# A change to a kernel

A Trainium2 kernel in raw Bass. Each change is traced through the code before it is run; then its result is given, and at the end why.

## The inputs

From the reference program:

~~~python
kernel_name = 'mk_gnn_preln_d4_gnn_r16_1c521f'
~~~

The reference program's inputs, by name, type and shape:

~~~text
x: float32 [3125, 256]
src: int32 [103125]
dst: int32 [103125]
edge_attr_18: float32 [103125, 18]
edge_attr_64: float32 [103125, 64]
edge_type_8: int32 [103125]
edge_weight: float32 [103125]
L0_gnn_Wqkv: float32 [256, 512]
L0_gnn_bqkv: float32 [512]
L0_gnn_Wk_rpe: float32 [18, 128]
L0_gnn_bk_rpe: float32 [128]
L0_gnn_Wq_rpe: float32 [18, 128]
L0_gnn_bq_rpe: float32 [128]
L1_gnn_Wq: float32 [256, 256]
L1_gnn_bq: float32 [256]
L1_gnn_Wk: float32 [256, 256]
L1_gnn_bk: float32 [256]
L1_gnn_Wv: float32 [256, 256]
L1_gnn_bv: float32 [256]
L1_gnn_We: float32 [64, 32]
L1_gnn_be: float32 [32]
L1_gnn_Wo: float32 [256, 256]
L1_gnn_bo: float32 [256]
L1_gnn_ln1_g: float32 [256]
L1_gnn_ln1_b: float32 [256]
L1_gnn_ln2_g: float32 [256]
L1_gnn_ln2_b: float32 [256]
L1_gnn_W1: float32 [256, 1024]
L1_gnn_b1: float32 [1024]
L1_gnn_W2: float32 [1024, 256]
L1_gnn_b2: float32 [256]
L1_gnn_alpha: float32 [1]
L1_gnn_beta: float32 [1]
L2_gnn_weight: float32 [8, 256, 256]
L2_gnn_gamma: float32 [256]
L2_gnn_beta: float32 [256]
L3_gnn_W: float32 [256, 256]
L3_gnn_attn_l: float32 [4, 64]
L3_gnn_attn_r: float32 [4, 64]
L3_gnn_bias: float32 [256]
~~~

## The kernel

This version passes the check below. Parts that the changes do not touch are left out, as marked.

~~~python
from contextlib import ExitStack, contextmanager
import concourse.bass as bass
from concourse import mybir
F32 = mybir.dt.float32
BF16 = mybir.dt.bfloat16
I32 = mybir.dt.int32
ALU = mybir.AluOpType
ACT = mybir.ActivationFunctionType
AX_X = mybir.AxisListType.X
P = 128
N, DIM, E = 3125, 256, 103125
BN = P - 2
NB = -(-N // BN)
NR = NB * BN
LAST = N - (NB - 1) * BN
G = 8
# ... lines 17 to 22 left out
PAIRS = G // 2
# ... lines 24 to 34 left out
GROUP = 5
MOST_HEADS = 16
GROUPS = NB // GROUP
# ... lines 38 to 45 left out
        self.kind, self.heads, self.order = kind, heads, order
        self.q_width, self.koff = q_width, koff
        self.msg_width = DIM + heads
        self.out_width = DIM + 2 * heads
# ... lines 50 to 83 left out
    for ident in (C.ident, C.ident_b):
# ... lines 85 to 134 left out
def make_conts(dve, O, step):
    dve.tensor_tensor(O.seg_prev[:], O.seg_prev[:], O.seg_head[:], ALU.is_equal).then_inc(step, 1)
    dve.wait_ge(step, 1)
    dve.tensor_tensor(O.cont_key[:], O.seg_prev[:], O.seg_head[:], ALU.mult).then_inc(step, 1)
# ... lines 139 to 141 left out
def sort_all(nc, C, A, x, by_src, by_dst, projected, kv0, q0, acc0, w_attr, attr_weights):
    ps = C.psum
# ... lines 144 to 149 left out
    H = projected.shape[1]
# ... lines 151 to 155 left out
    def at(j, b):
        return lambda k, o: j * (ROUND * k) + (b * k + o)
# ... lines 158 to 176 left out
    with phase(nc, "sort") as ph:
# ... lines 178 to 209 left out
        earlier = ph.sbuf("earlier", [P, 2, P], BF16)
# ... lines 211 to 303 left out
        def block_sums(pe, done):
            pe.wait_ge(starts_ready, 3 * done + 3)
            pe.transpose(ps[:, LAYOUT, 440:440 + NB], hist[:], C.ident[0:NB, 0:NB]).then_inc(sums, 1)
# ... lines 307 to 420 left out
        def scatter(K, attr_dram, words, beside, counts, done, prior):
# ... lines 422 to 516 left out
            def vector(dve):
# ... lines 518 to 521 left out
                def positions(j, b, d):
                    n, u, pair = at(j, b), b % 2, slice(2 * d, 2 * d + 2)
# ... lines 524 to 556 left out
            def tensor(pe):
# ... lines 558 to 585 left out
                def body(j, b, ahead, tail):
                    n, u = at(j, b), b % 2
                    pe.wait_ge(turned_copied, n(2, 2))
                    for d in range(PAIRS):
                        pe.wait_ge(table_ready, n(PAIRS, d + 1))
# ... lines 591 to 608 left out
                pe.wait_ge(table_ready, PAIRS * ISTEPS + 1)
# ... lines 610 to 620 left out
        class FirstPass:
# ... lines 622 to 629 left out
            def sync(sp, j, b, tail):
                if not opening(j, b, ROUND):
                    sp.wait_ge(feat_turned, at(j, b)(1, 1) - ROUND)
                if not tail:
                    sp.dma_start(feat[:, b], rows_main(feat_dram)[:, bass.ds(at(j, b)(G, 0), G), :]).then_inc(feat_in[b], 16)
# ... lines 635 to 697 left out
            def stage(act, j, b):
                act.wait_ge(feat_made, at(j, b)(1, 1))
                act.wait_ge(feat_stored[b % 2], turn_of(j, b) * 16)
                act.copy(feat_out[:, b % 2], ps[:, SPARE, 0:HALF * 2 * H].rearrange("p (c w) -> p c w", c=G)).then_inc(feat_staged, 1)
            @classmethod
            def scalar(cls, act, j, b, d, tail):
# ... lines 704 to 719 left out
                if d == 3:
                    act.wait_ge(feat_turned, at(j, b)(1, 1))
                    act.copy(feat_t[:, b % 2], ps[:, SPARE, :].rearrange("p (i e) -> p i e", i=HALF)).then_inc(feat_taken, 1)
# ... lines 723 to 739 left out
        heads_in = ph.sem("heads_in")
        conts_step = ph.sem("conts_step")
        conts_out = ph.sem("conts_out")
        conts_in = ph.sem("conts_in")
        class SecondPass:
# ... lines 745 to 757 left out
            def store(sp, j):
                sp.wait_ge(qkv_staged, j * 2 + 2)
                sp.sem_inc(stores_begun, 1)
                sp.dma_start(kv0[bass.ds(j * BN, BN), :], kv_row[0:BN, :]).then_inc(kv_stored, 16)
            @classmethod
            def sync(cls, sp, j, b, tail):
# ... lines 764 to 769 left out
                if (j, b) == (6, 2):
                    sp.wait_ge(conts_step, 2)
# ... lines 772 to 783 left out
            def vector(dve, j, b, tail):
                if tail:
                    return
                if (j, b) == (4, 2):
                    dve.wait_ge(heads_in, 16 * 5)
# ... lines 789 to 842 left out
            def scalar(act, j, b, d, tail):
# ... lines 844 to 852 left out
                if b == 2 and d == 1:
                    act.wait_ge(cur_turned, j + 1)
                    act.copy(cur_t[:], ps[:, SPARE, 0:2 * P].rearrange("p (k e) -> p k e", k=2)).then_inc(cur_copied, 1)
# ... lines 856 to 892 left out
def make_constants(nc, ctx):
    def sb(name, shape, dt=F32):
        return ctx.enter_context(nc.sbuf_tensor(name, shape, dt))
    C = Consts()
    C.psum = ctx.enter_context(nc.psum_tensor("banks", [P, 8, 512], F32))
    C.ident, C.ident_b = sb("ident", [P, P]), sb("ident_b", [P, P], BF16)
    C.lower, C.upper = sb("lower", [P, P]), sb("upper", [P, P])
    C.ones, C.to_next = sb("ones", [P, P]), sb("to_next", [P, P])
    C.zeros_b = sb("zeros_b", [P, P], BF16)
    C.iota, C.iota_i, C.iota_b = sb("iota", [P, P]), sb("iota_i", [P, P], I32), sb("iota_b", [P, P], BF16)
    C.columns, C.minus_p = sb("columns", [P, 2, P]), sb("minus_p", [P, 1])
    C.far_blank = sb("far_blank", [P, DIM + 2 * MOST_HEADS])
    C.far_blanked = nc.alloc_semaphore("far_blanked")
# ... lines 906 to 909 left out
    O = Order(label, attrs, width, **words)
    O.rec = nc.dram_tensor(f"{label}_records", (EP, width), F32, kind="Internal").ap()
    O.has_edges = sb("has_edges", [P, NB])
    O.duo_block = sb("duo_block", [1, STEPS], I32)
    O.cont_key, O.cont_all = sb("cont_key", [P, TB]), sb("cont_all", [P, TB * P])
    O.seg_prev, O.seg_head = sb("seg_prev", [P, TB]), sb("seg_head", [P, TB])
    O.conts = nc.dram_tensor(f"{label}_conts", (TB * P,), F32, kind="Internal").ap()
    O.blank = sb("blank", [P, G, width])
    O.blanked = nc.alloc_semaphore(f"{label}_blanked")
    return O
def blocks_of(eng, O, j, b, bufs):
    word = eng.value_load(O.duo_block[0:1, bass.ds(j * bufs + b, 1)])
    return [((word >> (5 * m)) & 31).with_bounds(min_val=0, max_val=NB - 1) for m in range(PAIRS)]
def edge_layer(nc, C, L, label, tab, q, acc, w_attr=None, beside=None):
    kind, H, O, koff = L.kind, L.heads, L.order, L.koff
    MW, OW, ps = L.msg_width, L.out_width, C.psum
    word0 = 0 if kind < 3 else O.attrs
    RW = O.width - word0
    seg, lo, idx = (O.words[w] - word0 for w in ("seg", "lo", "idx"))
    HG = G * H
    dh = DIM // H
    QW = L.q_width
    DU = {0: 2, 1: PAIRS, 3: 1}[kind]
    HOT = F32 if kind < 3 else BF16
    BANKS = (1, 2, 5)
    HALF_BANKS = (1, 3)
    LO_BANKS = {0: (5, 5), 1: (3, 3), 3: (3, 2)}[kind]
    SEG_BANK = {1: 0, 3: 5}.get(kind)
    SCORE_AT = (0, 2 * P) if kind == 0 else (4, P)
    EXP_AT = 3 * P if kind == 0 else 2 * P
    UNROLL = 12
    LOAD = 4
    ENDS = 96
    HELD = 4
    ROUNDS = -(-STEPS // UNROLL)
    FINAL = STEPS - (ROUNDS - 1) * UNROLL
    def at(j, b):
        return lambda k, o: j * (UNROLL * k) + (b * k + o)
    def size(j):
        return FINAL if isinstance(j, int) and j == ROUNDS - 1 else UNROLL
    def first_steps(j, b, n):
        return isinstance(j, int) and j * UNROLL + b < n
    def before(j, b, lag):
        if b >= lag:
            return j, b - lag
        return None if isinstance(j, int) and j == 0 else (j - 1, UNROLL + b - lag)
    def after(j, b, lead):
        if b + lead < size(j):
            return j, b + lead
        return None if isinstance(j, int) and j == ROUNDS - 1 else (j + 1, b + lead - UNROLL)
    def turn_of(j, b):
        return j * (UNROLL // BUFS) + b // BUFS
    def steps(eng, body):
        for j in repeated(eng, ROUNDS - 1):
            for b in range(UNROLL):
                body(j, b)
        for b in range(FINAL):
            body(ROUNDS - 1, b)
    def drained(body):
        for b in range(FINAL, FINAL + 3):
            body(ROUNDS - 1, b)
    def lagging(j, b, lag):
        if b < size(j):
            return before(j, b, lag)
        return (j, b - lag) if b - lag < FINAL else None
    with phase(nc, label) as ph:
        rec = ph.sbuf("rec", [P, UNROLL, G, RW])
        reci = rec[:].bitcast(I32)
        kv = ph.sbuf("kv", [P, BUFS, G, koff + OW])
        hot = ph.sbuf("hot", [P, 2, G, P])
        hot_t = ph.sbuf("hot_t", [P, 2, G, P], HOT)
        apart = ph.sbuf("apart", [P, G, P], BF16)
        off = ph.sbuf("off", [P, G, P], BF16)
        lo_b = ph.sbuf("lo_b", [P, G], BF16)
# ... lines 984 to 986 left out
        pen = ph.sbuf("pen", [HG, 3, P + 1])
        run_max = ph.sbuf("run_max", [HG, P])
        seg_max = ph.sbuf("seg_max", [HG, P])
        last_max = ph.sbuf("last_max", [HG, P])
        below = ph.sbuf("below", [HG, P])
        expo = ph.sbuf("expo", [HG, P])
        score = ph.sbuf("score", [P, G, H])
        score_raw = ph.sbuf("score_raw", [P, G, H])
        pair_sums = ph.sbuf("pair_sums", [P, HELD, PAIRS, OW])
# ... lines 996 to 1002 left out
        heads_in = ph.sem("heads_in")
        conts_step = ph.sem("conts_step")
        conts_out = ph.sem("conts_out")
        conts_in = ph.sem("conts_in")
        rec_in = [ph.sem(f"rec_in{i}") for i in range(UNROLL // LOAD)]
# ... lines 1008 to 1024 left out
        exp_turned = ph.sem("exp_turned")
        tail_copied = ph.sem("tail_copied")
# ... lines 1027 to 1031 left out
        summed = ph.sem("summed")
        sums_copied = ph.sem("sums_copied")
        ends_out = ph.sem("ends_out")
        added = ph.sem("added")
# ... lines 1036 to 1041 left out
        with ph.block() as block:
            @block.sync
            def _(sp):
                records = O.rec.rearrange("(t p) w -> p t w", p=P)
                def body(j, b):
# ... lines 1047 to 1049 left out
                    if not first_steps(j, b, UNROLL):
                        sp.wait_ge(score_done, at(j, b)(1, some) - UNROLL)
                    sp.dma_start(rec[:, b:b + some].rearrange("p s c w -> p (s c) w"),
                                 records[:, bass.ds(j * (UNROLL * G) + b * G, some * G), word0:O.width]).then_inc(rec_in[b // LOAD], 16)
# ... lines 1054 to 1056 left out
                    if beside and (j, b) == (3, 0):
                        sp.wait_ge(conts_step, 2)
# ... lines 1059 to 1067 left out
            def _(pool):
                def body(j, b):
                    r = b % BUFS
                    pool.wait_ge(rec_in[b // LOAD], j * 16 + 16)
                    for c in range(G):
                        if c % 4 == 0:
                            if not first_steps(j, b, BUFS):
                                pool.wait_ge(summed, at(j, b)(PAIRS, c // 2 + 2) - BUFS * PAIRS)
# ... lines 1076 to 1081 left out
            def _(pe):
# ... lines 1083 to 1096 left out
                def front(j, b):
# ... lines 1098 to 1101 left out
                    if kind == 0:
                        pe.wait_ge(attrs_copied, n(1, 0))
                        if not first_steps(j, b, 3):
                            pe.wait_ge(below_done, n(1, 1) - 3)
                            pe.wait_ge(tail_copied, n(1, 1) - 3)
# ... lines 1107 to 1112 left out
                    if kind == 1 and not first_steps(j, b, 3):
                        pe.wait_ge(tail_copied, n(1, 1) - 3)
                    pe.matmul(ps[0:HG, SEG_BANK, 0:P], seg_wide[:].rearrange("p g h -> p (g h)"), C.to_next[:],
                              start=True, stop=True).then_inc(front_turned, 1)
                def turn_seg(j, b):
                    n = at(j, b)
                    pe.wait_ge(front_copied, n(1, 0))
                    if not first_steps(j, b, 4):
                        pe.wait_ge(sums_copied, n(PAIRS, 1) - 3 * PAIRS)
                    pe.matmul(ps[0:HG, 6, OW:OW + P], seg_wide[:].rearrange("p g h -> p (g h)"), C.to_next[:],
                              start=True, stop=True).then_inc(seg_turned, 1)
                def expand_half(j, b, h):
                    n = at(j, b)
                    blocks = blocks_of(pe, O, j, b, UNROLL)
# ... lines 1127 to 1135 left out
                    for i in range(2):
                        rows = q[:, bass.ds(blocks[2 * h + i], 1), :].rearrange("p o w -> p (o w)")
                        for c in range(2):
                            last = pe.matmul(ps[:, first + i, 2 * QW * c + QW:2 * QW * c + 2 * QW], hot_t[:, b % 2, 4 * h + 2 * i + c, :], rows,
                                             start=False, stop=(c == 1), skip_group_check=True)
                    last.then_inc(at_edges, 1)
                def expand(j, b, pairs):
                    n = at(j, b)
                    blocks = blocks_of(pe, O, j, b, UNROLL)
                    if kind == 3:
                        pe.wait_ge(hot_t_ready, n(2, 2))
                        pe.wait_ge(edges_used, n(1, 0))
                        for c in range(G):
                            last = pe.matmul(ps[:, 1, 3 * H * c:3 * H * c + 3 * H], hot_t[:, b % 2, c, :],
                                             q_parts[:, bass.ds(blocks[c // 2], 1)].rearrange("p o i h -> p (o i h)"), start=True, stop=True)
                        last.then_inc(at_edges, 1)
                        return
                    for m in pairs:
                        bank = BANKS[(PAIRS * b + m) % 3]
                        out = ps[:, bank, :].rearrange("p (c w) -> p c w", c=2)
                        rows = q[:, bass.ds(blocks[m], 1), :].rearrange("p o w -> p (o w)")
                        if not (isinstance(j, int) and j == 0 and PAIRS * b + m < 3):
                            pe.wait_ge(edges_used, n(PAIRS, m) - 2)
                        pe.wait_ge(hot_t_ready, n(2, m // 2 + 1))
                        for c in range(2):
                            last = pe.matmul(out[:, c, :], hot_t[:, b % 2, 2 * m + c, :], rows, start=True, stop=True,
                                             skip_group_check=True)
                        last.then_inc(at_edges, 1)
                def turn_scores(j, b):
                    n = at(j, b)
                    pe.wait_ge(score_done, n(1, 1))
# ... lines 1167 to 1169 left out
                    if not first_steps(j, b, 1):
                        pe.wait_ge(below_done, n(1, 0))
                        if kind == 0:
                            pe.wait_ge(tail_copied, n(1, 0))
                    pe.sem_inc(turns_begun, 1)
                    bank, c0 = SCORE_AT
                    pe.transpose(ps[0:HG, bank, c0:c0 + P], score[:].rearrange("p g h -> p (g h)"), C.ident[:]).then_inc(score_turned, 1)
                def turn_back(j, b):
                    n = at(j, b)
                    pe.wait_ge(exp_done, n(1, 1))
                    pe.wait_ge(max_kept, n(1, 1))
                    ahead = after(j, b, 2)
                    if ahead and kind == 1:
                        pe.wait_ge(front_copied, at(*ahead)(1, 1))
                    if not first_steps(j, b, 1):
                        pe.wait_ge(tail_copied, n(1, 0))
                    if kind == 0 and not first_steps(j, b, 1):
                        pe.wait_ge(sums_copied, n(PAIRS, 2) - PAIRS)
                    pe.sem_inc(turns_begun, 1)
                    pe.transpose(ps[:, 0, EXP_AT:EXP_AT + HG], expo[:], C.ident[0:HG, 0:HG])
                    bank, c0 = (7, OW) if kind == 0 else (0, EXP_AT + HG)
                    pe.transpose(ps[:, bank, c0:c0 + HG], last_max[:], C.ident[0:HG, 0:HG]).then_inc(exp_turned, 1)
                def sums(j, b, h):
                    n = at(j, b)
                    if h == 0:
                        pe.wait_ge(hot_ready, n(1, 1))
                    pe.wait_ge(msg_done, n(2, h + 1))
                    newer, newest = after(j, b, 1), after(j, b, 3)
                    for m in (2 * h, 2 * h + 1):
                        if kind == 0 and m == 2 and newest:
                            pe.wait_ge(front_copied, n(1, 1) + 3)
                        if kind == 0 and m == 3 and newer:
                            pe.wait_ge(tail_copied, n(1, 1) + 1)
                        if not (first_steps(j, b, 1) and m < 2):
                            pe.wait_ge(sums_copied, n(PAIRS, m) - 1)
                        for c in (2 * m, 2 * m + 1):
                            last = pe.matmul(ps[:, 6 + m % 2, 0:OW], hot[:, b % 2, c, :], kv[:, b % BUFS, c, koff:koff + OW],
                                             start=(c % 2 == 0), stop=(kind != 1 and c % 2 == 1))
                        if kind != 1:
                            last.then_inc(summed, 1)
                def with_past(j, b, m):
                    n = at(j, b)
                    block = blocks_of(pe, O, j, b, UNROLL)[m]
                    if not (first_steps(j, b, 1) and m == 0):
                        pe.wait_ge(acc_kept, n(PAIRS, m))
                    pe.matmul(ps[:, 6 + m % 2, 0:OW], C.ident[0:BN, :],
                              acc[0:BN, bass.ds(block, 1), :].rearrange("p o w -> p (o w)"), start=False, stop=True).then_inc(summed, 1)
# ... lines 1217 to 1226 left out
                def body(j, b):
                    inside = b < size(j)
                    older, oldest = lagging(j, b, 1), lagging(j, b, 2)
# ... lines 1230 to 1258 left out
                def body_by_halves(j, b):
                    inside = b < size(j)
                    older, oldest = lagging(j, b, 1), lagging(j, b, 2)
# ... lines 1262 to 1279 left out
                def body_by_heads(j, b):
                    inside = b < size(j)
                    older, oldest = lagging(j, b, 1), lagging(j, b, 2)
# ... lines 1283 to 1291 left out
                    if older:
                        if oldest:
                            pe.wait_ge(msg_done, at(*oldest)(2, 2))
# ... lines 1295 to 1304 left out
            def _(act):
                ends_rows = C.ends[0:T, 0:OW].rearrange("(i q) w -> q i w", q=2)
                def columns(j, b):
                    act.wait_ge(rec_in[b // LOAD], j * 16 + 16)
                    act.copy(lo_b[:], rec[:, b, :, lo])
                    act.copy(seg_wide[:], rec[:, b, :, seg:seg + 1].to_broadcast([P, G, H])).then_inc(cols_ready, 1)
# ... lines 1311 to 1321 left out
                def front(j, b):
                    n = at(j, b)
                    act.wait_ge(front_turned, n(1, 1))
                    if kind == 0:
                        if not first_steps(j, b, 2):
                            act.wait_ge(at_edges, n(DU, 0) - DU)
                        act.copy(attr_t[:, b % 2], ps[0:K, 0, 0:2 * P].rearrange("k (h e) -> k h e", h=2)).then_inc(attrs_copied, 1)
# ... lines 1329 to 1331 left out
                    act.mul(pen[:, b % 3, 1:P], ps[0:HG, SEG_BANK, 1:P], BIG).then_inc(front_copied, 1)
                def penalties(j, b):
# ... lines 1334 to 1337 left out
                    act.mul(pen[:, b % 3, 1:P], ps[0:HG, 6, OW + 1:OW + P], BIG).then_inc(front_copied, 1)
                def one_hot(j, b, between=None):
# ... lines 1340 to 1346 left out
                    if not first_steps(j, b, 2):
                        act.wait_ge(summed, n(PAIRS, 0) - PAIRS)
                    act.wait_ge(off_ready, n(1, 1))
                    act.activation(hot[:, b % 2], off[:], ACT.Relu, bias=1.0, scale=-1.0).then_inc(hot_ready, 1)
                def exponentials(j, b):
                    act.wait_ge(below_done, at(j, b)(1, 1))
                    act.activation(expo[:], below[:], ACT.Exp).then_inc(exp_done, 1)
                def tails(j, b):
                    act.wait_ge(exp_turned, at(j, b)(1, 1))
                    if kind == 0:
                        r = b % BUFS
                        act.copy(kv[:, r, :, koff + DIM:koff + MW], ps[:, 0, EXP_AT:EXP_AT + HG].rearrange("p (c h) -> p c h", c=G))
                        act.copy(kv[:, r, :, koff + MW:koff + OW], ps[:, 7, OW:OW + HG].rearrange("p (c h) -> p c h", c=G)
                                 ).then_inc(tail_copied, 1)
                        return
                    act.copy(kv[:, b % BUFS, :, koff + DIM:koff + OW].rearrange("p c (i h) -> p i c h", i=2),
                             ps[:, 0, 2 * P:2 * P + 2 * HG].rearrange("p (i c h) -> p i c h", i=2, c=G)).then_inc(tail_copied, 1)
                def move_sums(j, b, pairs):
                    n = at(j, b)
                    if 0 in pairs and b % HELD == 0:
                        act.wait_ge(ends_out, j * (UNROLL // HELD * 16) + b // HELD * 16)
                    blocks = blocks_of(act, O, j, b, UNROLL) if kind == 1 else None
                    for m in pairs:
                        act.wait_ge(summed, n(PAIRS, m + 1))
                        if kind == 1:
                            act.copy(acc[:, bass.ds(blocks[m], 1), :].rearrange("p o w -> p (o w)"), ps[:, 6 + m % 2, 0:OW]
                                     ).then_inc(acc_kept, 1)
                            act.copy(pair_sums[ENDS:P, b % HELD, m, :], ps[ENDS:P, 6 + m % 2, 0:OW]).then_inc(sums_copied, 1)
                            continue
                        if not first_steps(j, b, 1):
                            act.wait_ge(added, n(PAIRS, m) - (PAIRS - 1))
                        act.copy(pair_sums[:, b % HELD, m, :], ps[:, 6 + m % 2, 0:OW]).then_inc(sums_copied, 1)
                    if PAIRS - 1 in pairs and (b % HELD == HELD - 1 or b == size(j) - 1):
                        held = b % HELD + 1
                        act.wait_ge(sums_copied, n(PAIRS, PAIRS))
                        act.dma_start(ends_rows[:, bass.ds(at(j, b + 1 - held)(PAIRS, 0), held * PAIRS), :],
                                      pair_sums[BN:P, 0:held].rearrange("p s m w -> p (s m) w")).then_inc(ends_out, 16)
# ... lines 1384 to 1393 left out
                def body(j, b):
                    inside = b < size(j)
                    older, oldest = lagging(j, b, 1), lagging(j, b, 2)
# ... lines 1397 to 1428 left out
                act.wait_ge(ends_out, -(-STEPS // HELD) * 16)
            @block.vector
            def _(dve):
# ... lines 1432 to 1446 left out
                def tie(j, b):
                    n = at(j, b)
                    dve.tensor_tensor(tied[:], rec[:, b, :, seg], O.cont_all[:, bass.ds(n(G, 0), G)], ALU.is_equal).then_inc(placed, 1)
                def place(j, b):
                    n = at(j, b)
                    if not first_steps(j, b, 2):
                        dve.wait_ge(off_ready, n(1, 0) - 1)
                    dve.wait_ge(placed, n(2, 1))
                    dve.scalar_tensor_tensor(out=column[:, b % 2, :], in0=tied[:], scalar=float(BN), in1=rec[:, b, :, lo],
                                             op0=ALU.mult, op1=ALU.max).then_inc(placed, 1)
                def scan(j, b, beside):
                    n = at(j, b)
                    behind = pen[:, b % 3]
                    dve.wait_ge(score_turned, n(1, 1))
                    dve.wait_ge(front_copied, n(1, 1))
                    bank, c0 = SCORE_AT
                    sc_t = ps[0:HG, bank, c0:c0 + P]
                    dve.tensor_tensor_scan(run_max[:], behind[:, 0:P], sc_t, -BIG, ALU.add, ALU.max).then_inc(scanned, 1)
                    if beside:
                        tie(*beside)
                    dve.wait_ge(scanned, n(2, 1))
                    dve.tensor_tensor_scan(seg_max[:, ::-1], behind[:, 1:P + 1][:, ::-1], run_max[:, ::-1], -BIG,
                                           ALU.add, ALU.max).then_inc(scanned, 1)
                    if beside:
                        place(*beside)
                    dve.wait_ge(scanned, n(2, 2))
                    dve.wait_ge(exp_turned, n(1, 0))
                    dve.tensor_tensor(below[:], sc_t, seg_max[:], ALU.subtract).then_inc(below_done, 1)
                    dve.scalar_tensor_tensor(out=last_max[:], in0=behind[:, 1:P + 1], scalar=0.0, in1=seg_max[:],
                                             op0=ALU.is_lt, op1=ALU.mult).then_inc(max_kept, 1)
                def add_sums(j, b, blocks, m):
                    n = at(j, b)
                    dve.wait_ge(sums_copied, n(PAIRS, m + 1))
                    if not (first_steps(j, b, 1) and m == 0):
                        dve.wait_ge(added, n(PAIRS, m))
                    rows = acc[:, bass.ds(blocks[m], 1), :].rearrange("p o w -> p (o w)")
                    dve.tensor_tensor(rows, pair_sums[:, b % HELD, m, :], rows, ALU.add).then_inc(added, 1)
                def weigh(j, b, h):
                    if h == 0:
                        dve.wait_ge(tail_copied, at(j, b)(1, 1))
                    t, r = slice(4 * h, 4 * h + 4), b % BUFS
                    v4 = kv[:, r, t, koff:koff + DIM].rearrange("p c (h d) -> p c h d", h=H)
                    exps = kv[:, r, t, koff + DIM:koff + MW]
                    if kind == 3:
                        exps = ps[:, 0, 2 * P:2 * P + HG].rearrange("p (c h) -> p c h", h=H)[:, t]
                    dve.tensor_tensor(v4, v4, bc(exps, dh), ALU.mult).then_inc(msg_done, 1)
                def bank_of(b, m):
                    return ps[:, BANKS[(PAIRS * b + m) % 3], :].rearrange("p (c w) -> p c w", c=2)
                def half_of(h):
                    first = HALF_BANKS[h]
                    return ps[:, first:first + 2, :].rearrange("p k (c w) -> p (k c) w", c=2)
                def key_half(j, b, h):
                    n, r = at(j, b), b % BUFS
                    if kind == 3 and h == 0:
                        dve.wait_ge(at_edges, n(1, 1))
                        dve.tensor_reduce(right[:], ps[:, 1, 0:3 * HG].rearrange("p (g i h) -> p g h i", g=G, i=3), AX_X, ALU.add
                                          ).then_inc(edges_used, 1)
                    dve.wait_ge(gathered[r][h], turn_of(j, b) * 64 + 64)
                    if kind == 0:
                        k4 = kv[:, r, 4 * h:4 * h + 4, 0:QW]
                        dve.wait_ge(at_edges, n(2, h + 1))
                        dve.tensor_tensor(k4, half_of(h)[:, :, 0:QW], k4, ALU.add).then_inc(keyed, 1)
                    if kind == 1:
                        t = slice(4 * h, 4 * h + 4)
                        k4 = kv[:, r, t, 0:QW].rearrange("p c (h d) -> p c h d", h=H)
                        ep = rec[:, b, t, 0:dh].unsqueeze(2).to_broadcast([P, 4, H, dh])
                        dve.tensor_tensor(k4, k4, ep, ALU.add).then_inc(keyed, 1)
                def multiply_half(j, b, h):
                    n, r = at(j, b), b % BUFS
                    dve.wait_ge(keyed, n(keyed_links, h + 1))
                    if kind == 0:
                        k4 = kv[:, r, 4 * h:4 * h + 4, 0:QW]
                        dve.tensor_tensor(k4, half_of(h)[:, :, QW:2 * QW], k4, ALU.mult).then_inc(edges_used, 1)
                        return
                    for m in (2 * h, 2 * h + 1):
                        k2 = kv[:, r, 2 * m:2 * m + 2, 0:QW]
                        dve.wait_ge(at_edges, n(PAIRS, m + 1))
                        dve.tensor_tensor(k2, bank_of(b, m), k2, ALU.mult).then_inc(edges_used, 1)
                def finish_scores(j, b, between):
                    n, r = at(j, b), b % BUFS
                    if kind == 3:
                        dve.wait_ge(edges_used, n(1, 1))
                        dve.tensor_tensor(score_raw[:], kv[:, r, :, 0:H], right[:], ALU.add).then_inc(keyed, 1)
                        if between:
                            between()
                        dve.wait_ge(keyed, n(1, 1))
                        dve.wait_ge(score_turned, n(1, 0))
                        dve.scalar_tensor_tensor(out=score[:], in0=score_raw[:], scalar=0.2, in1=score_raw[:],
                                                 op0=ALU.mult, op1=ALU.max).then_inc(score_done, 1)
                        return
                    dve.wait_ge(edges_used, n(DU, DU))
                    products = kv[:, r, :, 0:QW].rearrange("p g (h d) -> p g h d", h=H)
                    if kind == 0:
                        dve.wait_ge(score_turned, n(1, 0))
                        dve.tensor_reduce(score[:], products, AX_X, ALU.add).then_inc(score_done, 1)
                        if between:
                            between()
                        return
                    dve.tensor_reduce(score_raw[:], products, AX_X, ALU.add).then_inc(keyed, 1)
                    if between:
                        between()
                    dve.wait_ge(keyed, n(keyed_links, 3))
                    dve.wait_ge(score_turned, n(1, 0))
                    wt = rec[:, b, :, O.words["weight"]:O.words["weight"] + 1].to_broadcast([P, G, H])
                    dve.tensor_tensor(score[:], score_raw[:], wt, ALU.mult).then_inc(score_done, 1)
                def body(j, b):
                    inside = b < size(j)
                    older, oldest, gone = (lagging(j, b, lag) for lag in (1, 2, 3))
                    if kind == 1:
                        gone = None
                    here = (j, b) if inside else None
                    last_add = (lambda: add_sums(*gone, blocks, 3)) if gone else None
                    if beside and (j, b) == (2, 0):
                        dve.wait_ge(heads_in, 16 * 5)
# ... lines 1561 to 1563 left out
                    blocks = blocks_of(dve, O, *gone, UNROLL) if gone else None
# ... lines 1565 to 1572 left out
                    if older:
                        scan(*older, here)
                    elif inside:
                        tie(j, b)
                        place(j, b)
                    if gone and kind == 0:
                        add_sums(*gone, blocks, 1)
                    if inside:
                        key_half(j, b, 1)
                    if gone and kind > 0:
                        add_sums(*gone, blocks, 2)
                    if inside and kind < 3:
                        multiply_half(j, b, 1)
                    if oldest:
                        weigh(*oldest, 1)
                    if gone and kind == 0:
                        add_sums(*gone, blocks, 2)
                    if inside:
                        finish_scores(j, b, last_add)
                    elif gone:
                        last_add()
                steps(dve, body)
                drained(body)
def relation_sums(nc, C, O, label, tab, acc):
    word0 = O.attrs
    RW = O.width - word0
    lo, idx = O.words["lo"] - word0, O.words["rel"] - word0
    ps = C.psum
    BUFS = BUFS2
    UNROLL = 2 * BUFS
    SETS = 3
    LOAD = 4
    IOTA = 7
    ROUNDS = -(-STEPS // UNROLL)
    FINAL = STEPS - (ROUNDS - 1) * UNROLL
    def at(j, b):
        return lambda k, o: j * (UNROLL * k) + (b * k + o)
    def opening(j, b, n):
        return isinstance(j, int) and j * UNROLL + b < n
    def turn_of(j, b):
        return j * (UNROLL // BUFS) + b // BUFS
# ... lines 1614 to 1621 left out
    with phase(nc, label) as ph:
        rec = ph.sbuf("rec", [P, UNROLL, G, RW])
        reci = rec[:].bitcast(I32)
        rows = ph.sbuf("rows", [P, BUFS, G, DIM])
        hot = ph.sbuf("hot", [P, SETS, G, P])
        cleared = ph.sem("cleared")
        rec_in = [ph.sem(f"rec_in{i}") for i in range(UNROLL // LOAD)]
# ... lines 1629 to 1632 left out
        added = ph.sem("added")
        with ph.block() as block:
            @block.sync
            def _(sp):
                records = O.rec.rearrange("(t p) w -> p t w", p=P)
                def body(j, b, ahead):
# ... lines 1639 to 1641 left out
                    if not opening(j, b, UNROLL):
                        sp.wait_ge(step_summed, at(j, b)(1, some) - UNROLL)
                    sp.dma_start(rec[:, b:b + some].rearrange("p s c w -> p (s c) w"),
                                 records[:, bass.ds(j * (UNROLL * G) + b * G, some * G), word0:O.width]).then_inc(rec_in[b // LOAD], 16)
# ... lines 1646 to 1660 left out
            def _(pe):
                def body(j, b, ahead):
                    n = at(j, b)
                    if not opening(j, b, SETS):
                        pe.wait_ge(added, n(PAIRS, 0) - (SETS - 1) * PAIRS)
# ... lines 1666 to 1675 left out
            def _(dve):
# ... lines 1677 to 1688 left out
                def body(j, b, ahead):
# ... lines 1690 to 1697 left out
                    blocks = blocks_of(dve, O, j, b, UNROLL)
                    dve.wait_ge(step_summed, n(1, 1))
                    for m in range(PAIRS):
                        if not (opening(j, b, 1) and m == 0):
                            dve.wait_ge(added, n(PAIRS, m))
                        part = acc[:, bass.ds(blocks[m], 1), :].rearrange("p o w -> p (o w)")
                        dve.tensor_tensor(part, sum_of(b, m), part, ALU.add).then_inc(added, 1)
# ... lines 1705 to 1711 left out
class Parts:
    def __init__(self, ph, L, far_dram):
        H, OW = L.heads, L.out_width
# ... lines 1715 to 1746 left out
    def split_tiles(self, L, sbuf):
        H = L.heads
# ... lines 1749 to 1767 left out
def move_parts(act, C, L, S):
    for k in range(TB):
        act.wait_ge(S.conts_summed, k + 1)
        act.copy(S.sums[:, k, 0:L.msg_width], C.psum[:, FAR_BANKS[k % len(FAR_BANKS)], 0:L.msg_width]).then_inc(S.sums_ready, 1)
# ... lines 1772 to 1776 left out
        pool.indirect_dma_start(S.far_dram, bass.IndirectOffsetOnAxis(ap=S.row_i[:, k:k + 1], axis=0), S.sums[:, k, :], None
                                ).then_inc(S.far_out, 16)
def load_parts(sp, S):
    sp.wait_ge(S.far_out, 16 * TB)
    sp.wait_ge(S.far_cleared, 1)
    for g in range(GROUPS):
        rows = S.far_dram[GROUP * g * BN:GROUP * (g + 1) * BN, :]
        sp.dma_start(S.far[0:BN, group_of(g), :], rows.rearrange("(b p) w -> p b w", p=BN)).then_inc(S.far_in[part_of(g)], 16)
# ... lines 1785 to 1802 left out
def maxima(dve, L, S, home, part):
    H, MW = L.heads, L.msg_width
    blocks = blocks_in(part)
# ... lines 1806 to 1809 left out
    dve.tensor_tensor(S.shift[:, 0, blocks], own, most, ALU.subtract).then_inc(S.shift_ready, 1)
    dve.tensor_tensor(S.shift[:, 1, blocks], far, most, ALU.subtract).then_inc(S.shift_ready, 1)
def scales(dve, L, S, home, has_edges, part):
    H, MW = L.heads, L.msg_width
    blocks = blocks_in(part)
# ... lines 1815 to 1834 left out
def group_join(dve, L, S, home, g, done, extra=0):
# ... lines 1836 to 1858 left out
def split_parts(nc, C, L, ph, S, beside=Alone):
    H, O, MW, OW, ps = L.heads, L.order, L.msg_width, L.out_width, C.psum
    dh = DIM // H
    with ph.block() as block:
# ... lines 1863 to 1871 left out
        def _(sp):
            sp.wait_ge(S.cleared, 1)
            sp.dma_start(S.conts[:, 0:TB - 1, 0:OW],
                         C.ends[0:(TB - 1) * P, 0:OW].rearrange("(b p) w -> p b w", p=P)).then_inc(S.conts_in, 16)
            sp.dma_start(S.conts[0:TLAST, TB - 1, 0:OW], C.ends[(TB - 1) * P:T, 0:OW]).then_inc(S.conts_in, 16)
# ... lines 1877 to 1899 left out
        def _(dve):
# ... lines 1901 to 1920 left out
            dve.tensor_tensor(S.below[:], S.conts[:, :, MW:MW + H], turned, ALU.subtract).then_inc(S.conts_scaled, 1)
            dve.tensor_copy(S.sums[:, :, MW:MW + H], turned)
            dve.wait_ge(S.factor_done, 1)
            dve.tensor_tensor(S.conts[:, :, DIM:MW], S.conts[:, :, DIM:MW], S.factor[:], ALU.mult).then_inc(S.conts_ready, 1)
# ... lines 1925 to 1945 left out
def measure(dve, M, b, rows):
    dve.bn_stats(out=M.stats[:, b, :], in_=rows).then_inc(M.measured, 1)
# ... lines 1948 to 1964 left out
def join_and_project(nc, C, L, label, far_dram, home, x, tables, x_kept, h_kept, ln, weights, key_bias, q_scale, heads):
    ps, O = C.psum, L.order
# ... lines 1967 to 1969 left out
    with phase(nc, label) as ph:
        S = Parts(ph, L, far_dram)
# ... lines 1972 to 2043 left out
        with ph.block() as block:
# ... lines 2045 to 2091 left out
            def _(act):
# ... lines 2093 to 2102 left out
                for t in range(GROUPS + 1):
                    g = t
                    inside = g < GROUPS
# ... lines 2106 to 2130 left out
            def _(dve):
# ... lines 2132 to 2144 left out
                for t in range(GROUPS + 1):
                    g = t
                    inside = g < GROUPS
                    if inside:
# ... lines 2149 to 2151 left out
                        rows = x[:, group_of(g), :]
# ... lines 2153 to 2181 left out
    ps, O = C.psum, L.order
# ... lines 2183 to 2192 left out
        S = Parts(ph, L, far_dram)
# ... lines 2194 to 2515 left out
def batch_norm_and_tables(nc, C, label, agg, x, right, feat, gamma_dram, beta_dram, w_dram, att_l_dram, att_r_dram):
    ps = C.psum
    H = att_l_dram.shape[0]
# ... lines 2519 to 2521 left out
    with phase(nc, label) as ph:
# ... lines 2523 to 2544 left out
        summed = ph.sem("summed")
# ... lines 2546 to 2552 left out
        added = ph.sem("added")
# ... lines 2554 to 2722 left out
def combine(nc, C, L, label, far_dram, home, target, bias_dram, out):
    O = L.order
    with phase(nc, label) as ph:
        S = Parts(ph, L, far_dram)
# ... lines 2727 to 2743 left out
        with ph.block() as block:
            @block.sync
            def _(sp):
                for g in range(GROUPS):
                    b0, blocks = g * GROUP, GROUP - (g == GROUPS - 1)
# ... lines 2749 to 2758 left out
            def _(dve):
                maxima(dve, L, S, home, 0)
                dve.wait_ge(bias_added, GROUPS)
                for g in range(GROUPS):
# ... lines 2763 to 2767 left out
                    rows = target[:, group_of(g), :]
# ... lines 2769 to 2771 left out
        C = make_constants(nc, ctx)
        by_src = make_order(nc, ctx, "by_src", 18, 32, one=18, seg=19, lo=20, idx=21)
        by_dst = make_order(nc, ctx, "by_dst", 32, 40, seg=32, lo=33, idx=34, rel=35, weight=36)
        C.orders = (by_src, by_dst)
# ... lines 2776 to 2778 left out
        C.ends = table("ends", TB * P, DIM + 2 * MOST_HEADS)
        C.far_tables = [(heads, table(f"far{i}", FAR_ROWS + TB * P, DIM + 2 * heads))
                        for i, heads in enumerate((16, 8, A["L3_gnn_attn_l"].shape[0]))]
# ... lines 2782 to 2784 left out
        L = Layer(0, H0, by_src, P, P)
# ... lines 2786 to 2795 left out
        L = Layer(1, H1, by_dst, DIM, DIM)
# ... lines 2797 to 2805 left out
        L = Layer(3, H3, by_dst, H3, H3)
# ... lines 2807 to 2835 left out
~~~

## The check

Each version is built for the chip and then run in the instruction-level simulator with its race detector on. The run must end, and the outputs must be finite and agree with the reference within bounds. A version can fail by a data race, a semaphore race, a deadlock, NaN or inf, wrong values, a read of memory that it has not written, or a refusal by the build. The simulator fills memory that was never written with NaN and refuses most reads of bytes that still belong to an earlier tile.

## Change 1, to the kernel above

~~~diff
--- before.py
+++ after.py
@@ -937,6 +937,7 @@
     SEG_BANK = {1: 0, 3: 5}.get(kind)
     SCORE_AT = (0, 2 * P) if kind == 0 else (4, P)
     EXP_AT = 3 * P if kind == 0 else 2 * P
+    ODD_EXP_AT = L.out_width + P
     UNROLL = 12
     LOAD = 4
     ENDS = 96
@@ -972,6 +973,10 @@
         if b < size(j):
             return before(j, b, lag)
         return (j, b - lag) if b - lag < FINAL else None
+    def exps_of(b, h):
+        half = HG // 2
+        where = (6 + h, ODD_EXP_AT) if b % 2 else (0, EXP_AT + half * h)
+        return ps[:, where[0], where[1]:where[1] + half].rearrange("p (c h) -> p c h", h=H)
     with phase(nc, label) as ph:
         rec = ph.sbuf("rec", [P, UNROLL, G, RW])
         reci = rec[:].bitcast(I32)
@@ -1186,13 +1191,20 @@
                     if kind == 0 and not first_steps(j, b, 1):
                         pe.wait_ge(sums_copied, n(PAIRS, 2) - PAIRS)
                     pe.sem_inc(turns_begun, 1)
-                    pe.transpose(ps[:, 0, EXP_AT:EXP_AT + HG], expo[:], C.ident[0:HG, 0:HG])
+                    if kind == 0 and b % 2:
+                        for h in range(2):
+                            rows = slice(HG // 2 * h, HG // 2 * h + HG // 2)
+                            pe.transpose(ps[:, 6 + h, ODD_EXP_AT:ODD_EXP_AT + HG // 2], expo[rows, :], C.ident[rows, rows])
+                    else:
+                        pe.transpose(ps[:, 0, EXP_AT:EXP_AT + HG], expo[:], C.ident[0:HG, 0:HG])
                     bank, c0 = (7, OW) if kind == 0 else (0, EXP_AT + HG)
                     pe.transpose(ps[:, bank, c0:c0 + HG], last_max[:], C.ident[0:HG, 0:HG]).then_inc(exp_turned, 1)
                 def sums(j, b, h):
                     n = at(j, b)
                     if h == 0:
                         pe.wait_ge(hot_ready, n(1, 1))
+                        if kind == 0:
+                            pe.wait_ge(tail_copied, n(1, 1))
                     pe.wait_ge(msg_done, n(2, h + 1))
                     newer, newest = after(j, b, 1), after(j, b, 3)
                     for m in (2 * h, 2 * h + 1):
@@ -1202,6 +1214,8 @@
                             pe.wait_ge(tail_copied, n(1, 1) + 1)
                         if not (first_steps(j, b, 1) and m < 2):
                             pe.wait_ge(sums_copied, n(PAIRS, m) - 1)
+                            if kind == 0:
+                                pe.wait_ge(added, n(PAIRS, m) - 1)
                         for c in (2 * m, 2 * m + 1):
                             last = pe.matmul(ps[:, 6 + m % 2, 0:OW], hot[:, b % 2, c, :], kv[:, b % BUFS, c, koff:koff + OW],
                                              start=(c % 2 == 0), stop=(kind != 1 and c % 2 == 1))
@@ -1355,7 +1369,8 @@
                     act.wait_ge(exp_turned, at(j, b)(1, 1))
                     if kind == 0:
                         r = b % BUFS
-                        act.copy(kv[:, r, :, koff + DIM:koff + MW], ps[:, 0, EXP_AT:EXP_AT + HG].rearrange("p (c h) -> p c h", c=G))
+                        for h in range(2):
+                            act.copy(kv[:, r, 4 * h:4 * h + 4, koff + DIM:koff + MW], exps_of(b, h))
                         act.copy(kv[:, r, :, koff + MW:koff + OW], ps[:, 7, OW:OW + HG].rearrange("p (c h) -> p c h", c=G)
                                  ).then_inc(tail_copied, 1)
                         return
@@ -1371,6 +1386,9 @@
                         if kind == 1:
                             act.copy(acc[:, bass.ds(blocks[m], 1), :].rearrange("p o w -> p (o w)"), ps[:, 6 + m % 2, 0:OW]
                                      ).then_inc(acc_kept, 1)
+                            act.copy(pair_sums[ENDS:P, b % HELD, m, :], ps[ENDS:P, 6 + m % 2, 0:OW]).then_inc(sums_copied, 1)
+                            continue
+                        if kind == 0:
                             act.copy(pair_sums[ENDS:P, b % HELD, m, :], ps[ENDS:P, 6 + m % 2, 0:OW]).then_inc(sums_copied, 1)
                             continue
                         if not first_steps(j, b, 1):
@@ -1476,17 +1494,18 @@
                                              op0=ALU.is_lt, op1=ALU.mult).then_inc(max_kept, 1)
                 def add_sums(j, b, blocks, m):
                     n = at(j, b)
-                    dve.wait_ge(sums_copied, n(PAIRS, m + 1))
+                    dve.wait_ge(summed if kind == 0 else sums_copied, n(PAIRS, m + 1))
                     if not (first_steps(j, b, 1) and m == 0):
                         dve.wait_ge(added, n(PAIRS, m))
                     rows = acc[:, bass.ds(blocks[m], 1), :].rearrange("p o w -> p (o w)")
-                    dve.tensor_tensor(rows, pair_sums[:, b % HELD, m, :], rows, ALU.add).then_inc(added, 1)
+                    pair = ps[:, 6 + m % 2, 0:OW] if kind == 0 else pair_sums[:, b % HELD, m, :]
+                    dve.tensor_tensor(rows, pair, rows, ALU.add).then_inc(added, 1)
                 def weigh(j, b, h):
                     if h == 0:
-                        dve.wait_ge(tail_copied, at(j, b)(1, 1))
+                        dve.wait_ge(exp_turned if kind == 0 else tail_copied, at(j, b)(1, 1))
                     t, r = slice(4 * h, 4 * h + 4), b % BUFS
                     v4 = kv[:, r, t, koff:koff + DIM].rearrange("p c (h d) -> p c h d", h=H)
-                    exps = kv[:, r, t, koff + DIM:koff + MW]
+                    exps = exps_of(b, h) if kind == 0 else kv[:, r, t, koff + DIM:koff + MW]
                     if kind == 3:
                         exps = ps[:, 0, 2 * P:2 * P + HG].rearrange("p (c h) -> p c h", h=H)[:, t]
                     dve.tensor_tensor(v4, v4, bc(exps, dh), ALU.mult).then_inc(msg_done, 1)
@@ -1591,6 +1610,40 @@
                         finish_scores(j, b, last_add)
                     elif gone:
                         last_add()
+                def body_from_psum(j, b):
+                    inside = b < size(j)
+                    older, oldest, gone = (lagging(j, b, lag) for lag in (1, 2, 3))
+                    if beside and (j, b) == (2, 0):
+                        dve.wait_ge(heads_in, 16 * 5)
+                        make_conts(dve, beside, conts_step)
+                    if inside:
+                        key_half(j, b, 0)
+                        multiply_half(j, b, 0)
+                    if gone:
+                        blocks = blocks_of(dve, O, *gone, UNROLL)
+                        add_sums(*gone, blocks, 2)
+                        add_sums(*gone, blocks, 3)
+                    if oldest:
+                        weigh(*oldest, 0)
+                    if older:
+                        scan(*older, (j, b) if inside else None)
+                    elif inside:
+                        tie(j, b)
+                        place(j, b)
+                    if inside:
+                        key_half(j, b, 1)
+                    if oldest:
+                        blocks = blocks_of(dve, O, *oldest, UNROLL)
+                        add_sums(*oldest, blocks, 0)
+                        add_sums(*oldest, blocks, 1)
+                    if inside:
+                        multiply_half(j, b, 1)
+                    if oldest:
+                        weigh(*oldest, 1)
+                    if inside:
+                        finish_scores(j, b, None)
+                if kind == 0:
+                    body = body_from_psum
                 steps(dve, body)
                 drained(body)
 def relation_sums(nc, C, O, label, tab, acc):
~~~

### Trace

**Step 1. The hunks.**
1. `ODD_EXP_AT = L.out_width + P` is a new column offset.
2. `exps_of(b, h)` views bank 0 from `EXP_AT` for even steps, and bank 6+h from `ODD_EXP_AT` for odd ones.
3. `turn_back`, kind 0 and odd b: two half transposes of `expo` into banks 6 and 7; the `last_max` transpose stays in bank 7.
4. `sums`, kind 0: new waits on `tail_copied` and `added`.
5. `tails`: two ACT copies through `exps_of`.
6. `move_sums`, kind 0: only partitions 96 to 127 are copied to `pair_sums`, and the `added` wait is gone.
7. `add_sums`, kind 0: waits `summed` and reads PSUM bank 6+m%2.
8. `weigh`, kind 0: waits `exp_turned` and reads PSUM.
9. `body_from_psum` is a new DVE order for kind 0.

**Step 2. Columns and shapes.** `pen` has HG partitions, so HG is at most 128. With H=16, HG=128, OW=256+32=288 and `ODD_EXP_AT`=416. Half of HG is 64, so the halves take columns 416:480. In bank 6 the sums are 0:288 and the segment turn 288:416. In bank 7 the sums are 0:288 and `last_max` 288:416. Everything stays below 512 and no columns overlap. The view is 4 chunks by 16 heads, and the rows of `expo` run in (g h) order, so rows 64:128 are chunks 4 to 7, which is h=1. The values are right.

**Step 3. Operand rules.** The second half transpose reads partitions 64:128 with `C.ident[64:128, 64:128]`. Both operands start at 64, a legal row tile. The two halves go to different banks, so the warning about two row tiles in one bank does not reach them. In `add_sums` one input is PSUM and the other is `acc` in SBUF. In `weigh`, `v4` is SBUF and `exps` is PSUM. Each has a single PSUM tensor input, as the rule for VectorE asks. The output is in SBUF.

**Step 4. Is `pair_sums` still written wherever it is read?** For kind 0 the DVE no longer reads it. The store reads `pair_sums[BN:P, ...]`, partitions 126 and 127, and ACT writes 96 to 127. That is enough. The slot reuse wait on `ends_out` remains.

**Step 5. Deadlock, middle trip s=10.** DVE runs the first half of 10, then adds (7,2) and (7,3), weighs (8,0), scans 9, does key half 1, adds (8,0) and (8,1), multiplies half 1, weighs (8,1), and finishes 10. Adds (8,0) and (8,1) need `summed` 33 and 34. PE `sums(8,0)` needs `msg_done` 17, given by weigh (8,0), and `added` 31 and 32, given by adds (7,2) and (7,3). Those come earlier on DVE. `sums(8,1)` needs `msg_done` 18 and `added` 33 and 34, also available. The printed lines show no cycle. For s=0 and 1 neither `oldest` nor `gone` exists. At s=2 the adds of step 0 take m=0 without an `added` wait, which matches `first_steps(j, b, 1) and m == 0`. In the drain, s=STEPS+2 only adds pairs 2 and 3 of the last step. The count is complete, and the `added` targets keep the adds in order.

**Step 6. Is the tail of `kv` ready for `sums`?** `weigh` no longer waits for `tail_copied`, so `msg_done` no longer proves it. The line `pe.wait_ge(tail_copied, n(1, 1))` in `sums` closes this.

**Step 7. Odd exponentials against `sums` in banks 6 and 7.** For odd step 9, weigh (9,0) reads bank 6 before `msg_done` 19, and `sums(9,0)` waits for 19. Weigh (9,1) reads bank 7, and comes after add (9,1), which waits for `summed` 38, so the m=1 matmul has finished. Pair 2 waits for `msg_done` 20. For the reads of `weigh` this pairing is ordered.

**Step 8. Who orders the DVE read of the sums against other PE writes in those banks?** Take add (8,1), a DVE read of bank 7, columns 0:288. `turn_back(9)` writes bank 7 columns 288:416, and 416:480 since 9 is odd. Its waits are `exp_done` 10, `max_kept` 10, `tail_copied` 9 and `sums_copied` 4*9+2-4=34. Before the change, the only reader of the pair was ACT, and 34 proved that its read of (8,1) was over. Now `sums_copied` 34 proves only the ACT copy of partitions 96:128. The DVE read gives `added` 34, which `turn_back` never waits for. `max_kept` 10 comes from scan 9, which DVE issues before add (8,1), so it proves nothing about that add.

**Step 9. Could a later wait put `turn_back(9)` behind add (8,1)?** The `added` 34 wait stands in front of pair 3 of step 8 in `sums(8,1)`. But the same pair first needs `tail_copied` n(1,1)+1=10, which needs `turn_back(9)`. So `turn_back(9)` is issued before that wait and gets nothing from it. The calls in `body_by_halves` are left out; a wait there on `msg_done` 18 would close it, but no printed line shows one. After scan 9, ACT takes the exponential while DVE goes through key half 1 and the two adds, so both accesses can be live together.

**Step 10. Same question for bank 6.** `turn_seg(11)` writes bank 6 columns 288:416 after `sums_copied` 44+1-12=33. Add (8,0) reads bank 6 and ends with `added` 33, which is not awaited. `sums(8,1)` needs `front_copied` 9+3=12, so `turn_seg(11)` must precede it. This is a second unordered pair. That wait on disjoint columns can only serve the bank rule.

**Step 11. Bank 0 and the two readers.** For even step 8, weigh (8,0) reads bank 0 columns 384:448. `turn_scores(9)` writes 256:384 after `score_done` 10, `below_done` 9 and `tail_copied` 9. `tail_copied` formerly preceded a weigh that read only SBUF; now none of the three covers weigh (8,0), which runs one DVE step later. A hidden PE order through `at_edges` might cover it. Besides that, ACT `tails(8)` and DVE weigh (8,0) both start from `exp_turned` 9 on bank 0, and `move_sums` and `add_sums` both start from `summed` on one bank, partitions 96:127. The Trainium skill's PSUM page counts two engines reading one bank and quadrant as a collision, even at disjoint columns.

**Step 12. Weighing.** Values, shapes and progress hold by the printed lines. What does not hold is bank ordering: the DVE became a reader of banks 6, 7 and 0, while `turn_back`, `turn_seg` and `turn_scores` kept waits that cover ACT alone. Step 8 is the clearest fault, followed by step 10 and the shared reads of step 11. All are in the first layer, from its first few steps. The forecast is an unordered access to a PSUM bank; the unseen PE body leaves the main doubt.

Verdict before the run: it fails with a data race (chance of passing: 21 in 100).

### Result

The version failed with a data race.

~~~text
PsumBankConflict: PSUM bank conflict (core 0): DVE READ(banks) and the earlier PE WRITE(banks) both use PSUM bank 0, partitions 0-31, and nothing orders them: the earlier instruction is PE instruction #9075 and engine DVE is only synchronized with PE instructions through #9069.
Prior Instruction I-40971 :  PE Matmult out=[dt.float32@banks_set+128:[[4096, 128], [1, 128]]] in=[dt.float32@ident_set:[[128, 128], [1, 128]], dt.float32@edges0_rec_set+896:[[3072, 128], [1, 128]]] start_tensor_calc=True stop_tensor_calc=True is_transpose=True tile_size=(128, 128) tile_position=(0, 0)  update:S[edges0_front_turned]++1
Current Instruction I-57922 : DVE TensorTensor wait:S[edges0_exp_turned]>=1 out=[dt.float32@edges0_kv_set+128:[[13312, 128], [416, 4], [1, 256]]] in=[dt.float32@edges0_kv_set+128:[[13312, 128], [416, 4], [1, 256]], dt.float32@banks_set+384:[[4096, 128], [1, 64], [0, 16]]] op=AluOpType.mult  update:S[edges0_msg_done]++1
~~~

## Trying a fix

The DVE instruction is `weigh` of step 0, half 0: bank 0 from column 384, `exp_turned` 1. The PE one is `front` of step 3: 896 = 3*256 + 128, the second half of `rec`. That `front` waits `below_done` 1 and `tail_copied` 1, which cover `scan` and ACT, while the change made `weigh` a reader. Step 11 saw `weigh` uncovered against `turn_scores`. This repair puts `msg_done` in both, so `weigh` must lead the DVE step, since `front` likely precedes `sums` of step 0. With `weigh` before the next `scan`, bank 0 serves every step. Steps 8 and 10 need `added`; the paired ACT and DVE reads need `tail_copied` and `sums_copied` back.

~~~diff
--- before.py
+++ after.py
@@ -938,5 +938,4 @@
     SCORE_AT = (0, 2 * P) if kind == 0 else (4, P)
     EXP_AT = 3 * P if kind == 0 else 2 * P
-    ODD_EXP_AT = L.out_width + P
     UNROLL = 12
     LOAD = 4
@@ -976,6 +975,6 @@
     def exps_of(b, h):
         half = HG // 2
-        where = (6 + h, ODD_EXP_AT) if b % 2 else (0, EXP_AT + half * h)
-        return ps[:, where[0], where[1]:where[1] + half].rearrange("p (c h) -> p c h", h=H)
+        first = EXP_AT + half * h
+        return ps[:, 0, first:first + half].rearrange("p (c h) -> p c h", h=H)
     with phase(nc, label) as ph:
         rec = ph.sbuf("rec", [P, UNROLL, G, RW])
@@ -1109,4 +1108,5 @@
                         if not first_steps(j, b, 3):
                             pe.wait_ge(below_done, n(1, 1) - 3)
+                            pe.wait_ge(msg_done, n(2, 2) - 6)
                             pe.wait_ge(tail_copied, n(1, 1) - 3)
                         for u in range(2):
@@ -1125,4 +1125,5 @@
                     if not first_steps(j, b, 4):
                         pe.wait_ge(sums_copied, n(PAIRS, 1) - 3 * PAIRS)
+                        pe.wait_ge(added, n(PAIRS, 1) - 3 * PAIRS)
                     pe.matmul(ps[0:HG, 6, OW:OW + P], seg_wide[:].rearrange("p g h -> p (g h)"), C.to_next[:],
                               start=True, stop=True).then_inc(seg_turned, 1)
@@ -1176,4 +1177,6 @@
                         pe.wait_ge(below_done, n(1, 0))
                         if kind == 0:
+                            pe.wait_ge(msg_done, n(2, 0))
+                        if kind == 0:
                             pe.wait_ge(tail_copied, n(1, 0))
                     pe.sem_inc(turns_begun, 1)
@@ -1191,11 +1194,7 @@
                     if kind == 0 and not first_steps(j, b, 1):
                         pe.wait_ge(sums_copied, n(PAIRS, 2) - PAIRS)
+                        pe.wait_ge(added, n(PAIRS, 2) - PAIRS)
                     pe.sem_inc(turns_begun, 1)
-                    if kind == 0 and b % 2:
-                        for h in range(2):
-                            rows = slice(HG // 2 * h, HG // 2 * h + HG // 2)
-                            pe.transpose(ps[:, 6 + h, ODD_EXP_AT:ODD_EXP_AT + HG // 2], expo[rows, :], C.ident[rows, rows])
-                    else:
-                        pe.transpose(ps[:, 0, EXP_AT:EXP_AT + HG], expo[:], C.ident[0:HG, 0:HG])
+                    pe.transpose(ps[:, 0, EXP_AT:EXP_AT + HG], expo[:], C.ident[0:HG, 0:HG])
                     bank, c0 = (7, OW) if kind == 0 else (0, EXP_AT + HG)
                     pe.transpose(ps[:, bank, c0:c0 + HG], last_max[:], C.ident[0:HG, 0:HG]).then_inc(exp_turned, 1)
@@ -1495,5 +1494,5 @@
                 def add_sums(j, b, blocks, m):
                     n = at(j, b)
-                    dve.wait_ge(summed if kind == 0 else sums_copied, n(PAIRS, m + 1))
+                    dve.wait_ge(sums_copied, n(PAIRS, m + 1))
                     if not (first_steps(j, b, 1) and m == 0):
                         dve.wait_ge(added, n(PAIRS, m))
@@ -1503,5 +1502,5 @@
                 def weigh(j, b, h):
                     if h == 0:
-                        dve.wait_ge(exp_turned if kind == 0 else tail_copied, at(j, b)(1, 1))
+                        dve.wait_ge(tail_copied, at(j, b)(1, 1))
                     t, r = slice(4 * h, 4 * h + 4), b % BUFS
                     v4 = kv[:, r, t, koff:koff + DIM].rearrange("p c (h d) -> p c h d", h=H)
@@ -1617,4 +1616,7 @@
                         dve.wait_ge(heads_in, 16 * 5)
                         make_conts(dve, beside, conts_step)
+                    if oldest:
+                        weigh(*oldest, 0)
+                        weigh(*oldest, 1)
                     if inside:
                         key_half(j, b, 0)
@@ -1624,6 +1626,4 @@
                         add_sums(*gone, blocks, 2)
                         add_sums(*gone, blocks, 3)
-                    if oldest:
-                        weigh(*oldest, 0)
                     if older:
                         scan(*older, (j, b) if inside else None)
@@ -1631,6 +1631,4 @@
                         tie(j, b)
                         place(j, b)
-                    if inside:
-                        key_half(j, b, 1)
                     if oldest:
                         blocks = blocks_of(dve, O, *oldest, UNROLL)
@@ -1638,7 +1636,6 @@
                         add_sums(*oldest, blocks, 1)
                     if inside:
+                        key_half(j, b, 1)
                         multiply_half(j, b, 1)
-                    if oldest:
-                        weigh(*oldest, 1)
                     if inside:
                         finish_scores(j, b, None)
~~~

`front` of step 3 now waits `msg_done` 2, the end of both halves of `weigh` for step 0, so the reported pair is ordered. `turn_scores`, `turn_back` and `turn_seg` likewise wait for the DVE reads of their banks. The new risk is a deadlock: the PE and ACT bodies are left out, and a new wait could stand before the work it depends on. The counts fit the printed lines, which makes a pass somewhat likelier than not. Chance of passing: 62 in 100.

The patched version passed the check.

The run confirms a legal order with `weigh` first and no deadlock; the patched version was not run on a chip. The patch cures the fault and keeps both PSUM reads, but gives up the odd-step banks and DVE's freedom from ACT. "so `weigh` must lead the DVE step" is too strong: the guessed place of `front` asks only for half 1 before `add_sums` of that step, and the new `msg_done` wait in `turn_scores` asks for both halves before that step's `scan`, which waits for the transposed scores. The place of `front` was a guess, and no hunk was tested alone.

## Why change 1 failed

The rule is that two engines on one PSUM bank and quadrant must be ordered, even at disjoint columns; the PSUM page of the Trainium skill gives it. Before the change ACT's `tails` was the reader of the exponentials in bank 0, and `weigh` read their SBUF copy in `kv`, so `tail_copied` protected the bank. By that page a chip would be harmed too when the accesses overlap: `PSUM_COLLISION` and mostly wrong read data.

The trace in hindsight. Step 11 came nearest: it named `weigh` as an unprotected DVE reader of bank 0, but paired it with `turn_scores(9)`. No step examined `front`, and step 12's list of writers whose waits cover ACT alone leaves it out. Step 12 is also wrong that the DVE became a reader of bank 0 and that those waits cover ACT alone: `scan` already read the scores there, and `turn_scores` waits for it by `below_done`. What no wait covered was the new read in `weigh`. Step 12 ranked step 8 as the clearest fault; the first run stopped at a bank 0 pair, so it does not settle that ranking. The counts of steps 8 to 10 (34, 10, 33, 12) recount correctly. The patched version orders those bank 6 and 7 pairs by `added`, and no run showed them failing. Steps 9 and 11 rested partly on left-out PE bodies.

To carry over. When a read of PSUM moves from one engine to another, list every access by other engines to the same bank and quadrants, reads and other column ranges included. Check that a chain of waits orders each one before or after the new read. A wait raised by the old reader alone does not do this for a later write, unless the old reader had itself waited for the new read; and as long as the old reader still reads the bank, its reads must stay covered too, by that wait or through a chain of waits.
